# A change to a kernel

A Trainium2 kernel in raw Bass. Each change is traced through the code before it is run; then its result is given, and at the end why.

## The inputs

From the reference program:

~~~python
kernel_name = 'mk_conv_preact_d4_conv_nchw128_r4_c3ca42'
~~~

The reference program's inputs, by name, type and shape:

~~~text
x: float32 [4, 32, 16, 16]
L0_conv_w1: float32 [8, 32]
L0_conv_b1: float32 [8]
L0_conv_bn_gamma: float32 [8]
L0_conv_bn_beta: float32 [8]
L0_conv_bn_mean: float32 [8]
L0_conv_bn_var: float32 [8]
L0_conv_w2: float32 [49, 8]
L0_conv_b2: float32 [49]
L1_conv_conv1_w: float32 [32, 32, 3, 3]
L1_conv_conv1_b: float32 [32]
L1_conv_bn1_g: float32 [32]
L1_conv_bn1_b: float32 [32]
L1_conv_bn1_m: float32 [32]
L1_conv_bn1_v: float32 [32]
L1_conv_off_w: float32 [18, 32, 3, 3]
L1_conv_off_b: float32 [18]
L1_conv_dconv_w: float32 [32, 32, 3, 3]
L1_conv_dconv_b: float32 [32]
L1_conv_bn2_g: float32 [32]
L1_conv_bn2_b: float32 [32]
L1_conv_bn2_m: float32 [32]
L1_conv_bn2_v: float32 [32]
L2_conv_w_d: float32 [5, 32, 32, 1, 9]
L2_conv_w_u: float32 [5, 32, 32, 1, 9]
L2_conv_w_r: float32 [5, 32, 32, 9, 1]
L2_conv_w_l: float32 [5, 32, 32, 9, 1]
L3_conv_gn_weight: float32 [32]
L3_conv_gn_bias: float32 [32]
L3_conv_w1: float32 [64, 32]
L3_conv_b1: float32 [64]
L3_conv_w2: float32 [32, 64]
L3_conv_b2: float32 [32]
~~~

## The kernel

This version passes the check below. Parts that the changes do not touch are left out, as marked.

~~~python
from contextlib import ExitStack
import concourse.bass as bass
from concourse import mybir
F32 = mybir.dt.float32
BF16 = mybir.dt.bfloat16
ALU = mybir.AluOpType
ACT = mybir.ActivationFunctionType
AX = mybir.AxisListType
B, C, H, W = 4, 32, 16, 16
P = B * C
HW = H * W
Q = 32
RANK = 8
K7 = 7
FILTERS = RANK + 1
HALO7 = 8 + K7 - 1
ROWS7 = 11
UNITS7 = 5
HID_BANKS = (1, 2, 0, 1)
TAPS = 9
PAD = H + 2
OFFS = 2 * TAPS * B
NB = 3
STEPS = 20
LANE = 4 * H
DOTS = 4
ROUND = 12582912.0
KNN = 9
LINE = 128
LINES = 2
G = LINES * B
PARTS3 = 3 * KNN * B
SPAN = LINE * LINES
KB = KNN * B
TRIO = 3
VAR, GAMMA, BIAS, MEAN, BETA = (NB * i for i in range(5))
W1R = 5 * NB
GN_W, GN_B, FFN_B2, FFN_B1, EPS, OFF_B = (W1R + RANK * B + i for i in range(6))
NPAR = OFF_B + OFFS
C_AVG, C_PAIR, C_NORM, C_DOTS = 0, P, 2 * P, 2 * P + B
C_BASE = C_DOTS + DOTS * DOTS * B
C_IOTA = C_BASE + 2 * OFFS
NCST = C_IOTA + 16
CB_EYE, CB_NEG, CB_COUNT, CB_TAP, CB_ONE = 0, LINE, 2 * LINE, 2 * LINE + KNN * B, 2 * LINE + KNN * (B + G)
NCB = CB_ONE + LINE
W_OFF, W_DEF = 0, TAPS * OFFS
NW1 = W_DEF + TAPS * P
WARM = (9, 17, 9, 13, 1, 4)
SHIFT_BANK = 3
COLUMN_BANK = 2
HAT_GROUPS = ((0, 1), (1, 2), (2, 4), (4, 7), (7, 9))
OWN_GROUPS = 1
PAIRED_TAPS = 2
POOL_UNITS = {(6, 1)}
VECTOR_DRAINS = {27, 33, 35}
HAT_AT = {4: 2, 8: 3, 16: 4}
EARLY_STEPS = 4
BORDERS = 3
NT_ROWS = 2 * Q + B
SHIFTS = (1, PAD - 1, PAD, PAD + 1)
NEAR, FAR = 4, 4
NT_BANK, DOTS_BANK, RANK_BANK = 7, 5, 6
SPARE = TRIO * P
HALVES = (slice(0, P), slice(P, HW))
TURN_BANK = (0, 4)
IMAGE_BANK = 4
Z_BANKS = ((6, 7), (0, 1))
SUM_BANKS, SCALE_BANK = (6, 7), 2
H_BANKS, Y_BANKS = ((0, 1), (2, 3)), (4, 5)
def pieces(step):
    r = H // 2 ** (5 - step % 5)
    if step // 5 % 2:
        r = (H - r) % H
    return [(r, 0, H - r)] + ([(0, H - r, r)] if r else [])
def updates(steps):
    return sum(len(pieces(n)) for n in range(steps))
def build(nc, x_d, par_d, ident_d, taps_d, wconv_d, wa_d, wb_d, wc_d, cst_d, sel_d, sel0_d, cb_d, out_d):
    with ExitStack() as ctx:
        def sb(name, shape, dt=F32):
            return ctx.enter_context(nc.sbuf_tensor(name, shape, dt))
        def sem(name):
            return ctx.enter_context(nc.semaphore(name))
        def view(ap, *dims):
            return bass.AP(ap.tensor, ap.offset, [list(ap.ap[0])] + [list(d) for d in dims])
        ps = ctx.enter_context(nc.psum_tensor("ps", [P, 8, 512], F32))
        par = sb("par", [P, NPAR])
        ident = sb("ident", [P, P])
        cst = sb("cst", [P, NCST])
# ... lines 89 to 134 left out
        g3x = sb("g3x", [P, 3, PAD * W])
        norm32 = sb("norm32", [P, Q])
        norms0 = sb("norms0", [3 * Q, PAD * W])
        dots0 = sb("dots0", [P, 2, HW])
        lapw = sb("lapw", [P, 2 * W + LINE])
        lapn = sb("lapn", [P, LINE])
        avx = sb("avx", [P, LINES * B])
        df = sb("df", [B, 3, HW])
        mm = sb("mm", [B, 4])
        kn = sb("kn", [B, HW])
        neg = sb("neg", [B, B])
        nn = sb("nn", [P, LINES, KNN, B])
        nc_ = sb("nc_", [P, LINES, KNN, B])
        pr = sb("pr", [P, LINES, KNN, B])
        rec = sb("rec", [P, LINES * KB])
        sim = sb("sim", [P, LINES * KB + NEAR * B])
        ex = sb("ex", [P, LINES * KB])
        above = sb("above", [P, KNN - 1, LINES * KB], BF16)
        wf = sb("wf", [P, LINES, KNN, B])
        den = sb("den", [P, LINES * B])
        rden = sb("rden", [P, LINES, B])
        rdenx = sb("rdenx", [P, LINES, P])
        rb = sb("rb", [P, HW])
        prodt = sb("prodt", [P, LINES, KNN, P])
        sumt = sb("sumt", [P, LINES, TRIO, P])
        gn = sb("gn", [P, 12])
        gnout = sb("gnout", [P, HW])
        enh = sb("enh", [P, HW])
# ... lines 163 to 186 left out
        prod_v, prod_g = sem("prod_v"), sem("prod_g")
        turned, drained_a, drained_v = sem("turned"), sem("drained_a"), sem("drained_v")
        sampled, r1_ready = sem("sampled"), sem("r1_ready")
        g2_ready = sem("g2_ready")
        g1_shifted, columns_turned = sem("g1_shifted"), sem("columns_turned")
        y_laid = (sem("pair0_laid"), sem("pair1_laid"))
        z_done, band_doubled = sem("z_done"), sem("band_doubled")
        pair_updated = (sem("pair0_updated"), sem("pair1_updated"))
        rows_turned, image_turned = sem("rows_turned"), sem("image_turned")
        g3x_ready, absl_ready = sem("g3x_ready"), sem("absl_ready")
        fills_ready, lapw_ready = sem("fills_ready"), sem("lapw_ready")
        g3_ready, g3p_ready, sq_ready, map_v = sem("g3_ready"), sem("g3p_ready"), sem("sq_ready"), sem("map_v")
        g3c_ready, avg_done, avx_ready, lap_done = sem("g3c_ready"), sem("avg_done"), sem("avx_ready"), sem("lap_done")
        norms_done, norms0_ready, norms_turned = sem("norms_done"), sem("norms0_ready"), sem("norms_turned")
        dots_done, dots0_ready, dots_turned = sem("dots_done"), sem("dots0_ready"), sem("dots_turned")
        mm_ready, kn_ready = sem("mm_ready"), sem("kn_ready")
        nn_ready, rec_ready = sem("nn_ready"), sem("rec_ready")
        sim_ready, ex_ready, above_ready, rank_done = (
            sem("sim_ready"), sem("ex_ready"), sem("above_ready"), sem("rank_done"))
        gn_in, gn_paired, gn_std = sem("gn_in"), sem("gn_paired"), sem("gn_std")
        gn_ready, gnout_ready = sem("gn_ready"), sem("gnout_ready")
        wf_ready = sem("wf_ready")
        rden_ready, rdenx_ready, r_spread, rb_ready = (
            sem("rden_ready"), sem("rdenx_ready"), sem("r_spread"), sem("rb_ready"))
        p3_ready, sum_g, acc3_done = sem("p3_ready"), sem("sum_g"), sem("acc3_done")
        enh_ready, h_done, h_a, h_v = sem("enh_ready"), sem("h_done"), sem("h_a"), sem("h_v")
        ffn_done, xe_ready, y_ready = sem("ffn_done"), sem("xe_ready"), sem("y_ready")
        def group_of(k):
            return next(c for c, (k0, k1) in enumerate(HAT_GROUPS) if k0 <= k < k1)
        def hat_group(c):
            k0, k1 = HAT_GROUPS[c]
            return view(hats[:, 0, k0, 0, 0:1], (TAPS * 8 * 16, 2), (16, 8 * (k1 - k0)), (1, 16))
        def distances(c):
            k0, k1 = HAT_GROUPS[c]
            return (view(pos[:, 0, 8 * k0:8 * k0 + 1], (OFFS, 2), (1, 8 * (k1 - k0)), (0, 16)),
                    view(cst[:, C_IOTA:C_IOTA + 1], (0, 2), (0, 8 * (k1 - k0)), (1, 16)))
        def flat_group(c):
            k0, k1 = HAT_GROUPS[c]
            return view(hats[:, 0, k0, 0, 0:1], (TAPS * 8 * 16, 2), (1, 128 * (k1 - k0)))
        def turn_of(e):
            k, n = e // 4, e % 4
            return (k, n % 2, n // 2) if k < PAIRED_TAPS else (k, n // 2, n % 2)
        def turn_bank(e):
            return 1 + (e + 4) % 6
        def inner(padded):
            return padded[:, 1:1 + H, 1:1 + W]
        def rows(flat):
            return flat.rearrange("p (h w) -> p h w", w=W)
# ... lines 235 to 237 left out
        def _(sp):
            sp.dma_start(x0[:, :], x_d).then_inc(x_loaded, 16)
            sp.dma_start(par[:, :], par_d).then_inc(par_loaded, 16)
            sp.dma_start(ident[:, :], ident_d).then_inc(ident_loaded, 16)
            sp.dma_start(taps7[:, 0:4, :, :], taps_d[:, 0:4, :, :]).then_inc(taps_loaded, 16)
            sp.dma_start(sel0[:, :], sel0_d).then_inc(sel0_loaded, 16)
            sp.dma_start(taps7[:, 4:FILTERS, :, :], taps_d[:, 4:FILTERS, :, :]).then_inc(late_taps_loaded, 16)
            sp.dma_start(cst[:, :], cst_d).then_inc(cst_loaded, 16)
            sp.dma_start(wconv[:, :], wconv_d).then_inc(wa_loaded, 16)
            sp.dma_start(wa[:, 0:W_DEF], wa_d[:, 0:W_DEF]).then_inc(wa_loaded, 16)
# ... lines 248 to 257 left out
        def _(g):
            own = [0]
            def step(ins):
                own[0] += 1
                ins.then_inc(g_step, 1)
                g.wait_ge(g_step, own[0])
# ... lines 264 to 269 left out
            g.wait_ge(fold0_ready, 1)
            g.tensor_tensor(part0[:, 5, :], part0[:, 3, :], part0[:, 4, :], ALU.add).then_inc(sum0_ready, 1)
            g.wait_ge(g1_ready, 1)
            g.wait_ge(cst_loaded, 16)
# ... lines 274 to 285 left out
            def multiply(k, half):
                g.wait_ge(hats_ready, group_of(k) - OWN_GROUPS + 1)
                g.wait_ge(turned, 4 * (k - 1))
                g.tensor_tensor(
                    st[:, k % 2, half, :, :].rearrange("p b (y x) -> p b y x", x=W),
                    view(hats[:, half, k, 0, 0:1], (16, B), (1, H), (0, W)),
                    view(hats[:, half, k, B, 0:1], (16, B), (0, H), (1, W)), ALU.mult).then_inc(prod_g, 1)
# ... lines 293 to 296 left out
            for n in range(EARLY_STEPS):
                g.tensor_scalar(wband[:, n, :, :], wband[:, n, :, :], 2.0, None, ALU.mult).then_inc(early_doubled, 1)
            g.wait_ge(early_doubled, EARLY_STEPS)
            g.memset(sim[:, LINES * KB:], 0.0).then_inc(fills_ready, 1)
            step(g.memset(norm32[:, :], 0.0))
            g.tensor_copy(norm32[:, 0:B], cst[:, C_NORM:C_NORM + B]).then_inc(fills_ready, 1)
            step(g.memset(lapw[:, :], 0.0))
            g.wait_ge(ident_loaded, 16)
            g.wait_ge(fills_ready, 2)
            step(g.tensor_scalar(neg[:, :], ident[0:B, 0:B], -1.0, None, ALU.mult))
            step(g.tensor_scalar(lapw[:, W:W + LINE], ident[:, :], 4.0 / C, None, ALU.mult))
            step(g.tensor_scalar(lapn[:, :], ident[:, :], -1.0 / C, None, ALU.mult))
            for to in (0, 2 * W):
                band = lapw[:, to:to + LINE]
                step(g.tensor_tensor(band, band, lapn[:, :], ALU.add))
            for n, (to, frm) in enumerate(((W + 1, 0), (W, 1))):
                band = view(lapw[:, to:to + 1], (W, 8), (1, W - 1))
                g.tensor_tensor(band, band, view(lapn[:, frm:frm + 1], (W, 8), (1, W - 1)),
                                ALU.add).then_inc(lapw_ready, 1)
                g.wait_ge(lapw_ready, n + 1)
            g.wait_ge(g3_ready, 1)
            g.tensor_copy(view(g3x[:, 1, 0:1], (17 * W, 2), (1, W)),
                          view(g3v[:, 2, 1:2], (13 * PAD, 2), (1, W))).then_inc(g3x_ready, 1)
            g.wait_ge(g3p_ready, 3)
            for dx in (0, 2):
                g.tensor_copy(rows(g3x[:, dx, :]), g3v[:, :, dx:dx + W]).then_inc(g3x_ready, 1)
            g.wait_ge(mm_ready, 4)
            step(g.tensor_scalar(df[:, 2, :], df[:, 0, :], mm[:, 1:2], mm[:, 3:4], ALU.add, ALU.mult))
            step(g.tensor_scalar(df[:, 2, :], df[:, 2, :], 7.0, ROUND, ALU.mult, ALU.add))
            g.tensor_scalar(kn[:, :], df[:, 2, :], -(ROUND - 1.0), float(KNN), ALU.add, ALU.min).then_inc(kn_ready, 1)
            g.wait_ge(gn_ready, 1)
            g.wait_ge(kn_ready, 1)
            g.tensor_scalar(rows(gnout[:, :]), g3v[:, 1:1 + H, 1:1 + W], gn[:, 3:4], par[:, GN_B:GN_B + 1],
                            ALU.mult, ALU.add).then_inc(gnout_ready, 1)
            g.wait_ge(gnout_ready, 1)
            g.tensor_tensor(xg[:, :], x3[:, :], gnout[:, :], ALU.add).then_inc(g_step, 1)
            own[0] += 1
            for half in range(2):
                g.wait_ge(p3_ready, 2 * half + 1)
                g.tensor_tensor(sumt[:, half, :, :], prodt[:, half, 0:TRIO, :], prodt[:, half, TRIO:2 * TRIO, :],
                                ALU.add).then_inc(sum_g, 1)
            g.wait_ge(g_step, own[0])
            for n, pixels in enumerate(HALVES):
                g.wait_ge(enh_ready, n + 1)
                g.tensor_tensor(xe[:, pixels], enh[:, pixels], xg[:, pixels], ALU.add).then_inc(xe_ready, 1)
        @block.scalar
        def _(a):
            def norm_std(n):
                a.wait_ge(var_ready, n + 1)
                a.activation(std[:, n:n + 1], mv[:, n, 1:2], ACT.Sqrt,
                             bias=par[:, EPS:EPS + 1]).then_inc(std_ready, 1)
            a.wait_ge(zeros_ready, 1)
            a.activation(std[:, 4:5], zeros[:, 0:1], ACT.Sqrt).then_inc(a_step, 1)
            a.wait_ge(par_loaded, 16)
            norm_std(0)
            a.activation(bnstd[:, :], par[:, VAR:VAR + NB], ACT.Sqrt,
                         bias=par[:, EPS:EPS + 1]).then_inc(bn_std, 1)
            def zero_edge(edge):
                a.activation(edge.rearrange("p n t c -> p n (t c)"), view(zeros[0:Q, 0:1], (0, STEPS), (1, 3 * C)),
                             ACT.Copy).then_inc(band_zeroed, 1)
            zero_edge(wband[0:Q, :, TAPS:12, :])
            a.wait_ge(bn_ready, 1)
            a.wait_ge(f_done, 1)
            a.activation(f0[:, :], ps[0:Q, 0, 0:HW], ACT.Relu, bias=bnshift[0:Q, 0:1],
                         scale=bnscale[0:Q, 0:1]).then_inc(f_ready, 1)
            a.activation(fparts[0:Q, :], ps[0:Q, 0, 0:HW], ACT.Relu, bias=bnshift[0:Q, 0:1],
# ... lines 363 to 379 left out
            def hat(c):
                a.wait_ge(dist_ready, c + 1)
                a.activation(flat_group(c), flat_group(c), ACT.Abs).then_inc(absd_ready, 1)
                a.wait_ge(absd_ready, c - OWN_GROUPS + 1)
                a.activation(flat_group(c), flat_group(c), ACT.Relu, scale=-1.0, bias=1.0).then_inc(hats_ready, 1)
            for b in range(B):
                if b == 3:
# ... lines 387 to 406 left out
            a.wait_ge(sampled, 2 * TAPS)
            a.activation(r1[:, :], ps[:, 0, 0:HW], ACT.Relu, bias=bnshift[:, 2:3],
                         scale=bnscale[:, 2:3]).then_inc(r1_ready, 1)
            norm_std(2)
# ... lines 411 to 423 left out
            a.wait_ge(lap_done, 1)
            a.activation(df[:, 0, :], ps[0:B, RANK_BANK, HW:2 * HW], ACT.Abs).then_inc(absl_ready, 1)
            a.wait_ge(absl_ready, 1)
            a.activation(df[:, 1, :], df[:, 0, :], ACT.Copy, scale=-1.0).then_inc(absl_ready, 1)
            a.wait_ge(norms_turned, 1)
            a.activation(nn[:, :, :, :].rearrange("p l (y x) b -> p (l y) x b", x=3),
                         view(ps[:, NT_BANK, 0:1], (NT_ROWS, 3 * LINES), (Q, 3), (1, B)), ACT.Sqrt).then_inc(nn_ready, 1)
            a.wait_ge(dots_done, 1)
            a.activation(dots0[:, :, :].rearrange("p s n -> p (s n)"), ps[:, DOTS_BANK, :], ACT.Copy).then_inc(dots0_ready, 1)
            a.wait_ge(gn_paired, 1)
            a.activation(gn[:, 1:2], ps[:, 4, SPARE:SPARE + 1], ACT.Sqrt, bias=par[:, EPS:EPS + 1]).then_inc(gn_std, 1)
            a.wait_ge(sim_ready, 3)
            a.activation(ex[:, :], sim[:, 0:LINES * KB], ACT.Exp).then_inc(ex_ready, 1)
            a.wait_ge(rden_ready, 1)
            a.activation(rdenx[:, :, :].rearrange("p l (b c) -> p (l b) c", c=C),
                         view(rden[:, 0, 0:1], (1, LINES * B), (0, C)), ACT.Copy).then_inc(rdenx_ready, 1)
            a.wait_ge(r_spread, 1)
            a.activation(rb[:, :], ps[:, SCALE_BANK, 0:HW], ACT.Copy).then_inc(rb_ready, 1)
            for n, pixels in enumerate(HALVES):
                a.wait_ge(h_done, n + 1)
                a.activation(hff[:, 0, pixels], ps[:, H_BANKS[n][0], 0:P], ACT.Relu,
                             bias=par[:, FFN_B1:FFN_B1 + 1]).then_inc(h_a, 1)
        @block.vector
        def _(v):
            own = [0]
            def step(ins):
                own[0] += 1
                ins.then_inc(v_step, 1)
                v.wait_ge(v_step, own[0])
            def stats(n, image):
                step(v.bn_stats(st6[:, n, :], image))
                v.bn_aggr(mv[:, n, :], st6[:, n, :]).then_inc(var_ready, 1)
            def rstd_of(n):
                v.wait_ge(std_ready, n + 1)
                step(v.reciprocal(rstd[:, n:n + 1], std[:, n:n + 1]))
            def normed(n, out, image, signal):
                v.wait_ge(var_ready, n + 1)
                rstd_of(n)
                v.tensor_scalar(out, image, mv[:, n, 0:1], rstd[:, n:n + 1], ALU.subtract,
                                ALU.mult).then_inc(signal, 1)
# ... lines 464 to 474 left out
            step(v.tensor_tensor(bnrec[:, :], bnt[:, :], bnscale[:, :], ALU.mult))
            v.tensor_tensor(bnshift[:, :], bnrec[:, :], par[:, BETA:BETA + NB], ALU.add).then_inc(bn_ready, 1)
            v.wait_ge(g0_turned, 1)
            v.tensor_copy(g0t[:, :, :], ps[:, 2, 0:2 * P].rearrange("p (a b) -> p a b", a=2)).then_inc(g0t_ready, 1)
# ... lines 479 to 488 left out
            for i in range(1, UNITS7):
                n = 2 if i < UNITS7 - 1 else 1
                v.wait_ge(filt_done, i + 1)
                v.wait_ge(hid_ready, min(i + 1, 4))
                v.tensor_tensor(prod0[:, i, 0:n, :], ps[:, 3 + i, 0:n * HW].rearrange("p (a b) -> p a b", a=n),
                                hid[:, 2 * i - 1:2 * i - 1 + n, :], ALU.mult).then_inc(prod0_ready, 1)
                if i == 2:
                    v.wait_ge(prod0_ready, 3)
                    v.tensor_tensor(part0[:, 4, :], prod0[:, 2, 0, :], prod0[:, 2, 1, :],
                                    ALU.add).then_inc(fold0_ready, 1)
            v.wait_ge(prod0_ready, UNITS7 - 1)
            step(v.tensor_tensor(part0[:, 6, :], prod0[:, 3, 0, :], prod0[:, 3, 1, :], ALU.add))
# ... lines 501 to 514 left out
            v.tensor_tensor(hat_group(0), view(ps[:, 7, 0:1], (OFFS, 2), (1, 2 * B), (0, 16)),
                            base0[:, :, :, :], ALU.add).then_inc(dist_ready, 1)
            v.tensor_tensor(pos[:, :, :], ps[:, 7, 0:2 * OFFS].rearrange("p (a b) -> p a b", a=2),
                            base[:, :, :], ALU.add).then_inc(pos_ready, 1)
            def distance(c):
                dist, grid = distances(c)
                v.wait_ge(pos_ready, 1)
                v.tensor_tensor(hat_group(c), dist, grid, ALU.subtract).then_inc(dist_ready, 1)
            def own_hats(c):
                bits = flat_group(c).bitcast(mybir.dt.uint32)
                v.wait_ge(dist_ready, c + 1)
                step(v.tensor_scalar(bits, bits, 0x7FFFFFFF, None, ALU.bitwise_and))
                v.tensor_scalar(flat_group(c), flat_group(c), 1.0, 1.0, ALU.min,
                                ALU.subtract).then_inc(own_hats_ready, 1)
            def drain(e):
                k, kb, pair = turn_of(e)
                v.wait_ge(turned, e + 1)
                if k >= 2:
                    v.wait_ge(sampled, 2 * (k - 2) + kb + 1)
                v.tensor_copy(s[:, k % 2, kb, 2 * pair:2 * pair + 2, :],
                              ps[:, turn_bank(e), :].rearrange("p (a b) -> p a b", a=2)).then_inc(drained_v, 1)
            def multiply(k, half, low, count):
                c = group_of(k)
                v.wait_ge(*((own_hats_ready, c + 1) if c < OWN_GROUPS else (hats_ready, c - OWN_GROUPS + 1)))
                if k >= 2:
                    v.wait_ge(turned, 4 * (k - 1))
                v.tensor_tensor(
                    st[:, k % 2, half, low:low + count, :].rearrange("p b (y x) -> p b y x", x=W),
                    view(hats[:, half, k, low, 0:1], (16, count), (1, H), (0, W)),
                    view(hats[:, half, k, B + low, 0:1], (16, count), (0, H), (1, W)), ALU.mult).then_inc(prod_v, 1)
# ... lines 545 to 573 left out
            for n in range(STEPS):
                tens = yt if n < STEPS // 2 else ytb
                for pair in range(2):
                    v.wait_ge(z_done, 2 * n + pair + 1)
                    for frm, to, count in pieces(n):
                        lanes = view(tens[:, 2 * pair, to:to + 1], (H, 8), (1, count))
                        v.scalar_tensor_tensor(out=lanes, in0=view(ps[:, Z_BANKS[n >= STEPS // 2][pair], frm:frm + 1], (H, 8), (1, count)),
                                               scalar=0.0, in1=lanes, op0=ALU.max,
                                               op1=ALU.add).then_inc(pair_updated[pair], 1)
                if n == STEPS // 2 - 1:
                    for pair in range(2):
# ... lines 585 to 605 left out
            v.tensor_scalar(gn[:, 0:1], mv[:, 3, 1:2], rstd[:, 3:4], rstd[:, 3:4], ALU.mult,
                            ALU.mult).then_inc(gn_in, 1)
            for sign in range(2):
                v.wait_ge(absl_ready, sign + 1)
                v.tensor_reduce(mm[:, sign:sign + 1], df[:, sign, :], AX.X, ALU.max).then_inc(mm_ready, 1)
            v.wait_ge(mm_ready, 2)
            v.tensor_scalar(mm[:, 2:3], mm[:, 0:1], mm[:, 1:2], 1e-8, ALU.add, ALU.add).then_inc(mm_ready, 1)
            v.wait_ge(mm_ready, 3)
            v.reciprocal(mm[:, 3:4], mm[:, 2:3]).then_inc(mm_ready, 1)
            v.wait_ge(nn_ready, 1)
            step(v.tensor_scalar(nc_[:, :, :, :], nn[:, :, :, :], 1e-12, None, ALU.max))
            step(v.tensor_tensor(pr[:, :, :, :], nc_[:, :, :, :], view(nc_[:, 0, 4, 0:1], (KB, LINES), (0, KNN), (1, B)),
                                 ALU.mult))
            v.reciprocal(rec[:, :], pr[:, :, :, :].rearrange("p l k b -> p (l k b)")).then_inc(rec_ready, 1)
            v.wait_ge(rec_ready, 1)
            def some_k(tensor, k, count):
                return view(tensor[:, B * k:B * k + 1], (KB, LINES), (B, count), (1, B))
            v.tensor_tensor(some_k(sim, 4, 1), view(ps[:, NT_BANK, NT_ROWS + Q:NT_ROWS + Q + 1], (3 * NT_ROWS, LINES), (B, 1), (1, B)),
                            some_k(rec, 4, 1), ALU.mult).then_inc(sim_ready, 1)
            v.wait_ge(dots_turned, 1)
            v.tensor_tensor(some_k(sim, 5, DOTS), view(ps[:, 0, SPARE:SPARE + 1], (B, LINES), (512, DOTS), (1, B)),
                            some_k(rec, 5, DOTS), ALU.mult).then_inc(sim_ready, 1)
            v.tensor_tensor(some_k(sim, 0, DOTS), view(ps[:, 3, SPARE + 2 * B:SPARE + 2 * B + 1], (B, LINES), (-512, DOTS), (1, B)),
                            some_k(rec, 0, DOTS), ALU.mult).then_inc(sim_ready, 1)
            v.wait_ge(sim_ready, 3)
            v.wait_ge(fills_ready, 2)
            v.tensor_tensor(above[:, 0:NEAR, :], view(sim[:, B:B + 1], (B, NEAR), (1, LINES * KB)),
                            view(sim[:, 0:1], (0, NEAR), (1, LINES * KB)), ALU.is_gt).then_inc(above_ready, 1)
            v.tensor_tensor(view(above[:, NEAR, 0:1], (LINES * KB, FAR), (KB, LINES), (1, FAR * B)),
                            view(sim[:, B * (NEAR + 1):B * (NEAR + 1) + 1], (B, FAR), (KB, LINES), (1, FAR * B)),
                            view(sim[:, 0:1], (0, FAR), (KB, LINES), (1, FAR * B)), ALU.is_gt).then_inc(above_ready, 1)
            v.wait_ge(gn_std, 1)
            step(v.reciprocal(gn[:, 2:3], gn[:, 1:2]))
            v.tensor_tensor(gn[:, 3:4], gn[:, 2:3], par[:, GN_W:GN_W + 1], ALU.mult).then_inc(gn_ready, 1)
            v.wait_ge(ex_ready, 1)
            v.wait_ge(rank_done, 1)
            v.scalar_tensor_tensor(out=wf[:, :, :, :].rearrange("p l k b -> p (l k b)"), in0=ps[:, RANK_BANK, 0:LINES * KB],
                                   scalar=0.0, in1=ex[:, :], op0=ALU.is_lt, op1=ALU.mult).then_inc(wf_ready, 1)
            v.wait_ge(wf_ready, 1)
            def weigh(half, trio, count):
                v.tensor_tensor(view(prodt[:, half, TRIO * trio, 0:1], (TRIO * P, count), (C, TRIO * B), (1, C)),
                                view(ps[:, 3 * half + trio, 0:1], (512, count), (C, TRIO * B), (1, C)),
                                view(wf[:, half, TRIO * trio, 0:1], (TRIO * B, count), (1, TRIO * B), (0, C)),
                                ALU.mult).then_inc(p3_ready, 1)
            weigh(0, 0, 2)
            step(v.tensor_reduce(den[:, :], view(wf[:, 0, 0, 0:1], (KB, LINES), (1, B), (B, KNN)), AX.X, ALU.add))
            v.reciprocal(rden[:, :, :], den[:, :].rearrange("p (l b) -> p l b", b=B)).then_inc(rden_ready, 1)
            weigh(0, 2, 1)
            weigh(1, 0, 2)
            weigh(1, 2, 1)
            def scaled(n):
                v.wait_ge(acc3_done, n + 1)
                v.tensor_tensor(enh[:, HALVES[n]], ps[:, SUM_BANKS[n], 0:P], rb[:, HALVES[n]],
                                ALU.mult).then_inc(enh_ready, 1)
            def hidden_out(n):
                v.wait_ge(h_done, n + 1)
                v.tensor_scalar(hff[:, 1, HALVES[n]], ps[:, H_BANKS[n][1], 0:P], par[:, FFN_B1:FFN_B1 + 1], 0.0,
                                ALU.add, ALU.max).then_inc(h_v, 1)
            def result(n):
                v.wait_ge(xe_ready, n + 1)
                v.wait_ge(ffn_done, n + 1)
                v.scalar_tensor_tensor(out=y[:, HALVES[n]], in0=ps[:, Y_BANKS[n], 0:P], scalar=par[:, FFN_B2:FFN_B2 + 1],
                                       in1=xe[:, HALVES[n]], op0=ALU.add, op1=ALU.add).then_inc(y_ready, 1)
            v.wait_ge(rb_ready, 1)
            scaled(0)
            hidden_out(0)
            scaled(1)
            result(0)
            hidden_out(1)
            result(1)
        @block.tensor
        def _(t):
            def keep_warm(count, bank):
                for _ in range(count):
                    t.matmul(ps[:, bank, :], zeros[:, 0:P], zeros[:, :], start=True, stop=True)
            t.wait_ge(zeros_ready, 1)
            keep_warm(WARM[0], 7)
            t.wait_ge(ident_loaded, 16)
            t.wait_ge(par_loaded, 16)
# ... lines 685 to 687 left out
            last.then_inc(g0_turned, 1)
            t.matmul(ps[0:Q, 0, 0:HW], par[:, W1R:W1R + RANK * B], g0[:, :], start=True,
                     stop=True).then_inc(f_done, 1)
            def filters(i):
                n = 2 if i < UNITS7 - 1 else 1
                out = ps[:, 3 + i, 0:n * HW].rearrange("p (r y x) -> p r y x", r=n, x=W)
                for half in range(2):
                    lo = 3 if half == 0 else 0
                    y0 = 0 if half == 0 else H - ROWS7
                    last = t.matmul(out[:, :, y0:y0 + ROWS7, :], g0t[:, half, :],
                                    taps7[:, 2 * i:2 * i + n, lo:lo + ROWS7, :],
                                    start=(half == 0), stop=(half == 1), skip_group_check=True)
                last.then_inc(filt_done, 1)
            def spread(i):
                if i == 3:
                    t.wait_ge(hid_ready, 1)
                for j in range(2):
                    r = 2 * i + j
                    last = t.matmul(ps[:, HID_BANKS[i], HW * j:HW * j + HW], sel0[:, P * r:P * r + P], fparts[:, :],
                                    start=True, stop=True)
                last.then_inc(hid_done, 1)
# ... lines 709 to 766 left out
            def drained(e):
                v_count = sum(d <= e for d in VECTOR_DRAINS)
                if e in VECTOR_DRAINS:
                    t.wait_ge(drained_v, v_count)
                else:
                    t.wait_ge(drained_a, e + 1 - v_count)
            def products_of(k, pair):
                if k < PAIRED_TAPS:
                    t.wait_ge(prod_v, 4 * k + 2 * pair + 2)
                    return
                done = [(i, h) for i in range(PAIRED_TAPS, k + 1) for h in range(2)]
                pool = sum(u in POOL_UNITS for u in done)
                t.wait_ge(prod_v, 4 * PAIRED_TAPS + len(done) - pool)
                if (k, 0) in POOL_UNITS or (k, 1) in POOL_UNITS:
                    t.wait_ge(prod_g, pool)
            def turn_hats(e):
                k, kb, pair = turn_of(e)
                products_of(k, pair)
                if 2 <= e < 6:
                    t.wait_ge(mixed_ready, e - 1)
                if e >= 6:
                    drained(e - 6)
                for i in range(2):
                    for half in range(2):
                        last = t.transpose(ps[:, turn_bank(e), HW * i + P * half:HW * i + P * half + P],
                                           st[:, k % 2, half, 2 * pair + i, P * kb:P * kb + P], ident[:, :])
                last.then_inc(turned, 1)
            def sample(k):
                for kb in range(2):
                    for e in range(4 * k, 4 * k + 4):
                        if turn_of(e)[1] == kb:
                            drained(e)
                    for b in range(B):
                        col = TAPS * C * b + C * k
                        last = t.matmul(ps[Q * b:Q * b + Q, 0, 0:HW], mixed[:, kb, col:col + C],
                                        s[:, k % 2, kb, b, :], start=(k == 0 and kb == 0),
                                        stop=(k == TAPS - 1 and kb == 1))
                    last.then_inc(sampled, 1)
# ... lines 805 to 815 left out
            def turn_rows(pair):
                t.wait_ge(pair_updated[pair], updates(STEPS // 2))
                for n in range(16):
                    j, i = n % 4, (n + n // 4) % 4
                    last = t.matmul(ps[Q * i:Q * i + Q, TURN_BANK[pair] + j, 0:Q],
                                    ident[Q * j:Q * j + Q, Q * j:Q * j + Q],
                                    view(yt[Q * j:Q * j + Q, 2 * pair, i:i + 1], (LANE, 2), (4, 4), (H, 4)),
                                    start=True, stop=True)
                last.then_inc(rows_turned, 1)
            def turn_image(pair):
                t.wait_ge(pair_updated[pair], updates(STEPS))
                for n in range(8):
                    i, b = n % 4, 2 * pair + (n + n // 4) % 2
                    last = t.matmul(ps[Q * b:Q * b + Q, IMAGE_BANK + i, 0:LANE],
                                    ident[Q * i:Q * i + Q, Q * i:Q * i + Q], ytb[Q * i:Q * i + Q, b, :],
                                    start=True, stop=True)
                last.then_inc(image_turned, 1)
# ... lines 833 to 841 left out
            for n in range(STEPS):
# ... lines 843 to 852 left out
                for pair in range(2):
# ... lines 854 to 857 left out
                    for d in (0, -1, 1):
                        frm, to, count = max(d, 0), max(-d, 0), 4 - abs(d)
                        for low in (0, 64):
                            at = 4 * (1 - d) + low // Q
                            last = t.matmul(
# ... lines 863 to 865 left out
                                tens[:, 2 * pair:2 * pair + 2, H * frm:H * (frm + count)],
                                start=(d == 0), stop=(d == 1), skip_group_check=True)
                    last.then_inc(z_done, 1)
            for pair in range(2):
                turn_image(pair)
            def turn_patch(half, dy, dx):
                return t.transpose(ps[:, 3 * half + dy, P * dx:P * dx + P],
                                   g3x[:, dx, P * half + W * dy:P * half + W * dy + P], ident[:, :])
            keep_warm(WARM[3], 0)
            t.wait_ge(lapw_ready, 2)
            t.wait_ge(g3c_ready, 1)
            for half in range(2):
                last = t.matmul(ps[:, RANK_BANK, B * half:B * half + B], g3x[:, 1, W + P * half:W + P * half + P],
                                cst[:, C_NORM:C_NORM + B], start=True, stop=True)
            last.then_inc(avg_done, 1)
            for half, dy in ((0, 1), (1, 1), (0, 2), (1, 0)):
                turn_patch(half, dy, 1)
            t.wait_ge(sq_ready, 1)
            for dx in range(3):
                last = t.matmul(ps[Q * dx:Q * dx + Q, NT_BANK, 0:PAD * W], norm32[:, :],
                                view(maps[:, 0, dx:dx + 1], (PAD, PAD), (1, W)), start=True, stop=True)
            last.then_inc(norms_done, 1)
            t.wait_ge(avx_ready, 1)
            for half in range(2):
                last = t.matmul(ps[0:B, RANK_BANK, HW + 112 * half:HW + 112 * half + 144], avx[:, B * half:B * half + B],
                                lapw[:, W - W * half:W - W * half + 144], start=(half == 0), stop=(half == 1),
                                skip_group_check=True)
            last.then_inc(lap_done, 1)
            t.wait_ge(g3x_ready, 1)
            turn_patch(0, 0, 1)
            t.wait_ge(norms0_ready, 1)
            for half in range(2):
                for dy in range(3):
                    at, frm = NT_ROWS * (3 * half + dy), P * half + W * dy
                    last = t.transpose(ps[:, NT_BANK, at:at + NT_ROWS], norms0[0:NT_ROWS, frm:frm + P],
                                       ident[0:NT_ROWS, 0:NT_ROWS])
            last.then_inc(norms_turned, 1)
            for m, off in enumerate(SHIFTS):
                t.wait_ge(map_v, m + 1)
                last = t.matmul(ps[Q * m:Q * m + B, DOTS_BANK, :], cst[:, C_NORM:C_NORM + B],
                                view(maps[:, 1 + m, PAD + 1 - off:PAD + 2 - off], (off, 2), (PAD, H), (1, W)),
                                start=True, stop=True)
            last.then_inc(dots_done, 1)
            t.wait_ge(gn_in, 1)
            t.matmul(ps[:, 4, SPARE:SPARE + 1], cst[:, C_PAIR:C_PAIR + P], gn[:, 0:1], start=True,
                     stop=True).then_inc(gn_paired, 1)
            t.wait_ge(g3x_ready, 3)
            for dy in range(2):
                turn_patch(0, dy, 0)
                turn_patch(0, dy, 2)
            t.wait_ge(dots0_ready, 1)
            for back in range(2):
                for half in range(2):
                    for m in range(DOTS):
                        at, group = SPARE + 2 * B * back + B * half, slice(Q * m, Q * m + B)
                        last = t.transpose(ps[:, m, at:at + B], dots0[group, 1 - back, HALVES[half]],
                                           ident[group, group])
            last.then_inc(dots_turned, 1)
            t.wait_ge(gn_std, 1)
            turn_patch(1, 1, 0)
            turn_patch(1, 1, 2)
            for dx in range(3):
                turn_patch(1, 2, dx)
            t.wait_ge(mm_ready, 1)
            t.wait_ge(wc_loaded, 32)
            t.matmul(view(ps[:, RANK_BANK, 0:1], (KB, LINES), (B, KNN), (1, B)), cb[0:1, CB_ONE:CB_ONE + LINE],
                     view(cb[0:1, CB_TAP:CB_TAP + 1], (0, LINES), (G, KNN), (1, B)),
                     start=True, stop=False, skip_group_check=True)
            t.wait_ge(sim_ready, 3)
            for half, dy in ((0, 2), (1, 0)):
                turn_patch(half, dy, 0)
                turn_patch(half, dy, 2)
            keep_warm(WARM[4], 7)
            def rank(o):
                n = (KNN - o) * B
                for k, sign in ((0, CB_EYE), (o, CB_NEG)):
                    last = t.matmul(view(ps[:, RANK_BANK, B * k:B * k + 1], (KB, LINES), (1, n)), cb[:, sign:sign + LINE],
                                    view(above[:, o - 1, 0:1], (KB, LINES), (1, n)),
                                    start=False, stop=False, skip_group_check=True)
                return last
            t.wait_ge(above_ready, 1)
            for o in range(1, NEAR + 1):
                rank(o)
            t.wait_ge(above_ready, 2)
            for o in range(NEAR + 1, KNN):
                rank(o)
            t.wait_ge(kn_ready, 1)
            for half in range(2):
                last = t.matmul(ps[:, RANK_BANK, KB * half:KB * half + KB], kn[:, LINE * half:LINE * half + LINE],
                                view(neg[:, 0:1], (0, KNN), (1, B)),
                                start=False, stop=True, skip_group_check=True)
            last.then_inc(rank_done, 1)
            keep_warm(WARM[5], 7)
            def hidden(n, image, first):
                for b in range(B):
                    i, j = b // 2, b % 2
                    last = t.matmul(ps[64 * j:64 * j + 64, H_BANKS[n][i], 0:P],
                                    wc[C * b:C * b + C, P * i + 64 * j:P * i + 64 * j + 64], image[C * b:C * b + C, HALVES[n]],
                                    start=first, stop=not first, skip_group_check=True)
                return last
            def add_turned(half, term, first=False, last=False):
                return t.matmul(ps[:, SUM_BANKS[half], 0:P], term, ident[:, :], start=first, stop=last)
            def add_own(half):
                for k in range(2 * TRIO, KNN):
                    add_turned(half, prodt[:, half, k, :], first=(k == 2 * TRIO))
            def add_sums(half):
                t.wait_ge(sum_g, half + 1)
                for k in range(TRIO):
                    last = add_turned(half, sumt[:, half, k, :], last=(k == TRIO - 1))
                last.then_inc(acc3_done, 1)
            def outputs(n):
                t.wait_ge(h_a, n + 1)
                t.wait_ge(h_v, n + 1)
                for b in range(B):
                    i, j = b // 2, b % 2
                    last = t.matmul(ps[C * b:C * b + C, Y_BANKS[n], 0:P],
                                    wc[64 * j:64 * j + 64, P * (2 + i) + C * b:P * (2 + i) + C * b + C],
                                    hff[64 * j:64 * j + 64, i, HALVES[n]], start=True, stop=True)
                last.then_inc(ffn_done, 1)
            t.wait_ge(gnout_ready, 1)
            t.wait_ge(p3_ready, 1)
            hidden(0, gnout, True)
            t.wait_ge(p3_ready, 2)
            add_own(0)
            t.wait_ge(rdenx_ready, 1)
            for half in range(2):
                last = t.transpose(ps[:, SCALE_BANK, P * half:P * half + P], rdenx[:, half, :], ident[:, :])
            last.then_inc(r_spread, 1)
            add_sums(0)
            t.wait_ge(p3_ready, 4)
            add_own(1)
            t.wait_ge(rb_ready, 1)
            hidden(1, gnout, True)
            t.wait_ge(enh_ready, 1)
            hidden(0, enh, False).then_inc(h_done, 1)
            add_sums(1)
            outputs(0)
            t.wait_ge(enh_ready, 2)
            hidden(1, enh, False).then_inc(h_done, 1)
            outputs(1)
def kernel(**inputs):
    import ml_dtypes
    import numpy as np
    import concourse.bacc as bacc
    from concourse.bass_utils import run_bass_kernel_spmd
    f = {k: np.asarray(v) for k, v in inputs.items()}
    f32 = np.float32
    def per_channel(a):
        return np.tile(a, B)[:, None]
    def per_map(a):
        return np.concatenate([np.repeat(a, B), np.ones(P - RANK * B, f32)])[:, None]
    w1 = np.zeros((B, C, RANK, B), f32)
    for b in range(B):
        w1[b, :, :, b] = f['L0_conv_w1'].T
    off_b = np.repeat(f['L1_conv_off_b'], B)
    par = np.concatenate([
        np.concatenate([per_map(f['L0_conv_' + r]), per_channel(f['L1_conv_' + c1]),
                        per_channel(f['L1_conv_' + c2])], 1)
# ... lines 1024 to 1026 left out
    ] + [w1.reshape(P, RANK * B), per_channel(f['L3_conv_gn_weight']),
         per_channel(f['L3_conv_gn_bias']), per_channel(f['L3_conv_b2']),
         np.tile(f['L3_conv_b1'], 2)[:, None],
         np.full((P, 1), 1e-5, f32), np.tile(off_b, (P, 1))], 1)
    filt = np.concatenate([f['L0_conv_b2'][:, None], f['L0_conv_w2']], 1).reshape(K7, K7, FILTERS)
    taps = np.zeros((8, W, FILTERS, HALO7, W), f32)
    for n in range(8):
        for x in range(W):
            for xo in range(max(0, x - 3), min(W, x + 4)):
                taps[n, x, :, n:n + K7, xo] = filt[::-1, x - xo + 3, :].T
    off = np.zeros((B, C, TAPS, TAPS, 2, B), f32)
# ... lines 1038 to 1051 left out
    cst = np.zeros((P, NCST), f32)
# ... lines 1053 to 1058 left out
    for half in range(2):
# ... lines 1060 to 1084 left out
    args = [nc.dram_tensor(k, a.shape, F32 if a.dtype == f32 else BF16, kind="ExternalInput").ap()
            for k, a in arrays.items()]
    out = nc.dram_tensor("out", (P, HW), F32, kind="ExternalOutput").ap()
# ... lines 1088 to 1091 left out
~~~

## The check

Each version is built for the chip and then run in the instruction-level simulator with its race detector on. The run must end, and the outputs must be finite and agree with the reference within bounds. A version can fail by a data race, a semaphore race, a deadlock, NaN or inf, wrong values, a read of memory that it has not written, or a refusal by the build. The simulator fills memory that was never written with NaN and refuses most reads of bytes that still belong to an earlier tile. The race detector takes semaphore waits and drains, with what follows from them, as order. Queue order serves between TensorE's matmuls and transposes, except in the row-tile case below; on another engine it does not order a compute instruction's write after an earlier compute instruction's read, whatever the distance. It also counts as data races, when nothing orders them, two engines on one PSUM bank and 32-partition quadrant, reads included; two matmuls from different row tiles of one tiling mode into one bank and quadrant; and two Pool instructions in which different Q7 cores both read or both write the same 16 partitions, the cores being counted from each operand's start partition. A wait on an engine's compute instruction covers its earlier compute instructions. Most reads of SBUF or PSUM bytes last written under another tensor's name are refused, padding included.

## Change 1, to the kernel above

~~~diff
--- before.py
+++ after.py
@@ -45,7 +45,7 @@
 NCB = CB_ONE + LINE
 W_OFF, W_DEF = 0, TAPS * OFFS
 NW1 = W_DEF + TAPS * P
-WARM = (9, 17, 9, 13, 1, 4)
+WARM = (9, 17, 9, 13, 1)
 SHIFT_BANK = 3
 COLUMN_BANK = 2
 HAT_GROUPS = ((0, 1), (1, 2), (2, 4), (4, 7), (7, 9))
@@ -141,8 +141,8 @@
         avx = sb("avx", [P, LINES * B])
         df = sb("df", [B, 3, HW])
         mm = sb("mm", [B, 4])
-        kn = sb("kn", [B, HW])
-        neg = sb("neg", [B, B])
+        kn = sb("kn", [B, HW], BF16)
+        neg = sb("neg", [B, B], BF16)
         nn = sb("nn", [P, LINES, KNN, B])
         nc_ = sb("nc_", [P, LINES, KNN, B])
         pr = sb("pr", [P, LINES, KNN, B])
@@ -193,7 +193,7 @@
         z_done, band_doubled = sem("z_done"), sem("band_doubled")
         pair_updated = (sem("pair0_updated"), sem("pair1_updated"))
         rows_turned, image_turned = sem("rows_turned"), sem("image_turned")
-        g3x_ready, absl_ready = sem("g3x_ready"), sem("absl_ready")
+        g3x_ready, absl_ready, patches_turned = sem("g3x_ready"), sem("absl_ready"), sem("patches_turned")
         fills_ready, lapw_ready = sem("fills_ready"), sem("lapw_ready")
         g3_ready, g3p_ready, sq_ready, map_v = sem("g3_ready"), sem("g3p_ready"), sem("sq_ready"), sem("map_v")
         g3c_ready, avg_done, avx_ready, lap_done = sem("g3c_ready"), sem("avg_done"), sem("avx_ready"), sem("lap_done")
@@ -208,7 +208,7 @@
         wf_ready = sem("wf_ready")
         rden_ready, rdenx_ready, r_spread, rb_ready = (
             sem("rden_ready"), sem("rdenx_ready"), sem("r_spread"), sem("rb_ready"))
-        p3_ready, sum_g, acc3_done = sem("p3_ready"), sem("sum_g"), sem("acc3_done")
+        p3_ready, sum_g, sum_v, acc3_done = sem("p3_ready"), sem("sum_g"), sem("sum_v"), sem("acc3_done")
         enh_ready, h_done, h_a, h_v = sem("enh_ready"), sem("h_done"), sem("h_a"), sem("h_v")
         ffn_done, xe_ready, y_ready = sem("ffn_done"), sem("xe_ready"), sem("y_ready")
         def group_of(k):
@@ -323,7 +323,7 @@
             g.wait_ge(mm_ready, 4)
             step(g.tensor_scalar(df[:, 2, :], df[:, 0, :], mm[:, 1:2], mm[:, 3:4], ALU.add, ALU.mult))
             step(g.tensor_scalar(df[:, 2, :], df[:, 2, :], 7.0, ROUND, ALU.mult, ALU.add))
-            g.tensor_scalar(kn[:, :], df[:, 2, :], -(ROUND - 1.0), float(KNN), ALU.add, ALU.min).then_inc(kn_ready, 1)
+            g.tensor_scalar(kn[:, :], df[:, 2, :], -(ROUND - 1.0), None, ALU.add).then_inc(kn_ready, 1)
             g.wait_ge(gn_ready, 1)
             g.wait_ge(kn_ready, 1)
             g.tensor_scalar(rows(gnout[:, :]), g3v[:, 1:1 + H, 1:1 + W], gn[:, 3:4], par[:, GN_B:GN_B + 1],
@@ -431,7 +431,7 @@
             a.wait_ge(dots_done, 1)
             a.activation(dots0[:, :, :].rearrange("p s n -> p (s n)"), ps[:, DOTS_BANK, :], ACT.Copy).then_inc(dots0_ready, 1)
             a.wait_ge(gn_paired, 1)
-            a.activation(gn[:, 1:2], ps[:, 4, SPARE:SPARE + 1], ACT.Sqrt, bias=par[:, EPS:EPS + 1]).then_inc(gn_std, 1)
+            a.activation(gn[:, 1:2], ps[:, 5, SPARE:SPARE + 1], ACT.Sqrt, bias=par[:, EPS:EPS + 1]).then_inc(gn_std, 1)
             a.wait_ge(sim_ready, 3)
             a.activation(ex[:, :], sim[:, 0:LINES * KB], ACT.Exp).then_inc(ex_ready, 1)
             a.wait_ge(rden_ready, 1)
@@ -648,10 +648,13 @@
                                 view(wf[:, half, TRIO * trio, 0:1], (TRIO * B, count), (1, TRIO * B), (0, C)),
                                 ALU.mult).then_inc(p3_ready, 1)
             weigh(0, 0, 2)
+            v.wait_ge(patches_turned, 1)
+            weigh(0, 2, 1)
             step(v.tensor_reduce(den[:, :], view(wf[:, 0, 0, 0:1], (KB, LINES), (1, B), (B, KNN)), AX.X, ALU.add))
             v.reciprocal(rden[:, :, :], den[:, :].rearrange("p (l b) -> p l b", b=B)).then_inc(rden_ready, 1)
-            weigh(0, 2, 1)
+            v.wait_ge(patches_turned, 3)
             weigh(1, 0, 2)
+            v.wait_ge(patches_turned, 4)
             weigh(1, 2, 1)
             def scaled(n):
                 v.wait_ge(acc3_done, n + 1)
@@ -668,6 +671,8 @@
                                        in1=xe[:, HALVES[n]], op0=ALU.add, op1=ALU.add).then_inc(y_ready, 1)
             v.wait_ge(rb_ready, 1)
             scaled(0)
+            v.wait_ge(sum_g, 2)
+            v.tensor_tensor(sumt[:, 1, :, :], sumt[:, 1, :, :], prodt[:, 1, 2 * TRIO:KNN, :], ALU.add).then_inc(sum_v, 1)
             hidden_out(0)
             scaled(1)
             result(0)
@@ -878,8 +883,6 @@
                 last = t.matmul(ps[:, RANK_BANK, B * half:B * half + B], g3x[:, 1, W + P * half:W + P * half + P],
                                 cst[:, C_NORM:C_NORM + B], start=True, stop=True)
             last.then_inc(avg_done, 1)
-            for half, dy in ((0, 1), (1, 1), (0, 2), (1, 0)):
-                turn_patch(half, dy, 1)
             t.wait_ge(sq_ready, 1)
             for dx in range(3):
                 last = t.matmul(ps[Q * dx:Q * dx + Q, NT_BANK, 0:PAD * W], norm32[:, :],
@@ -891,8 +894,6 @@
                                 lapw[:, W - W * half:W - W * half + 144], start=(half == 0), stop=(half == 1),
                                 skip_group_check=True)
             last.then_inc(lap_done, 1)
-            t.wait_ge(g3x_ready, 1)
-            turn_patch(0, 0, 1)
             t.wait_ge(norms0_ready, 1)
             for half in range(2):
                 for dy in range(3):
@@ -906,13 +907,9 @@
                                 view(maps[:, 1 + m, PAD + 1 - off:PAD + 2 - off], (off, 2), (PAD, H), (1, W)),
                                 start=True, stop=True)
             last.then_inc(dots_done, 1)
-            t.wait_ge(gn_in, 1)
-            t.matmul(ps[:, 4, SPARE:SPARE + 1], cst[:, C_PAIR:C_PAIR + P], gn[:, 0:1], start=True,
-                     stop=True).then_inc(gn_paired, 1)
             t.wait_ge(g3x_ready, 3)
-            for dy in range(2):
-                turn_patch(0, dy, 0)
-                turn_patch(0, dy, 2)
+            for dy, dx in ((0, 1), (0, 0), (0, 2), (1, 1)):
+                turn_patch(0, dy, dx)
             t.wait_ge(dots0_ready, 1)
             for back in range(2):
                 for half in range(2):
@@ -921,21 +918,18 @@
                         last = t.transpose(ps[:, m, at:at + B], dots0[group, 1 - back, HALVES[half]],
                                            ident[group, group])
             last.then_inc(dots_turned, 1)
-            t.wait_ge(gn_std, 1)
-            turn_patch(1, 1, 0)
-            turn_patch(1, 1, 2)
-            for dx in range(3):
-                turn_patch(1, 2, dx)
+            t.wait_ge(gn_in, 1)
+            t.matmul(ps[:, 5, SPARE:SPARE + 1], cst[:, C_PAIR:C_PAIR + P], gn[:, 0:1], start=True,
+                     stop=True).then_inc(gn_paired, 1)
             t.wait_ge(mm_ready, 1)
             t.wait_ge(wc_loaded, 32)
             t.matmul(view(ps[:, RANK_BANK, 0:1], (KB, LINES), (B, KNN), (1, B)), cb[0:1, CB_ONE:CB_ONE + LINE],
                      view(cb[0:1, CB_TAP:CB_TAP + 1], (0, LINES), (G, KNN), (1, B)),
                      start=True, stop=False, skip_group_check=True)
+            turn_patch(1, 1, 1)
             t.wait_ge(sim_ready, 3)
-            for half, dy in ((0, 2), (1, 0)):
-                turn_patch(half, dy, 0)
-                turn_patch(half, dy, 2)
-            keep_warm(WARM[4], 7)
+            turn_patch(0, 1, 0)
+            turn_patch(0, 1, 2)
             def rank(o):
                 n = (KNN - o) * B
                 for k, sign in ((0, CB_EYE), (o, CB_NEG)):
@@ -943,19 +937,25 @@
                                     view(above[:, o - 1, 0:1], (KB, LINES), (1, n)),
                                     start=False, stop=False, skip_group_check=True)
                 return last
+            t.wait_ge(kn_ready, 1)
+            for half in range(2):
+                last = t.matmul(ps[:, RANK_BANK, KB * half:KB * half + KB], kn[:, LINE * half:LINE * half + LINE],
+                                view(neg[:, 0:1], (0, KNN), (1, B)),
+                                start=False, stop=False, skip_group_check=True)
             t.wait_ge(above_ready, 1)
             for o in range(1, NEAR + 1):
                 rank(o)
             t.wait_ge(above_ready, 2)
             for o in range(NEAR + 1, KNN):
-                rank(o)
-            t.wait_ge(kn_ready, 1)
-            for half in range(2):
-                last = t.matmul(ps[:, RANK_BANK, KB * half:KB * half + KB], kn[:, LINE * half:LINE * half + LINE],
-                                view(neg[:, 0:1], (0, KNN), (1, B)),
-                                start=False, stop=True, skip_group_check=True)
+                last = rank(o)
             last.then_inc(rank_done, 1)
-            keep_warm(WARM[5], 7)
+            for half, dy, pieces_of in ((0, 2, (1, 0, 2)), (1, 0, (1, 0, 2)), (1, 1, (0, 2)), (1, 2, (1, 0, 2))):
+                if (half, dy) == (1, 2):
+                    t.wait_ge(gn_std, 1)
+                for dx in pieces_of:
+                    last = turn_patch(half, dy, dx)
+                last.then_inc(patches_turned, 1)
+            keep_warm(WARM[4], 7)
             def hidden(n, image, first):
                 for b in range(B):
                     i, j = b // 2, b % 2
@@ -965,13 +965,9 @@
                 return last
             def add_turned(half, term, first=False, last=False):
                 return t.matmul(ps[:, SUM_BANKS[half], 0:P], term, ident[:, :], start=first, stop=last)
-            def add_own(half):
-                for k in range(2 * TRIO, KNN):
-                    add_turned(half, prodt[:, half, k, :], first=(k == 2 * TRIO))
-            def add_sums(half):
-                t.wait_ge(sum_g, half + 1)
+            def add_sums(half, first):
                 for k in range(TRIO):
-                    last = add_turned(half, sumt[:, half, k, :], last=(k == TRIO - 1))
+                    last = add_turned(half, sumt[:, half, k, :], first=(first and k == 0), last=(k == TRIO - 1))
                 last.then_inc(acc3_done, 1)
             def outputs(n):
                 t.wait_ge(h_a, n + 1)
@@ -986,19 +982,21 @@
             t.wait_ge(p3_ready, 1)
             hidden(0, gnout, True)
             t.wait_ge(p3_ready, 2)
-            add_own(0)
+            for k in range(2 * TRIO, KNN):
+                add_turned(0, prodt[:, 0, k, :], first=(k == 2 * TRIO))
+            t.wait_ge(sum_g, 1)
+            add_sums(0, False)
             t.wait_ge(rdenx_ready, 1)
             for half in range(2):
                 last = t.transpose(ps[:, SCALE_BANK, P * half:P * half + P], rdenx[:, half, :], ident[:, :])
             last.then_inc(r_spread, 1)
-            add_sums(0)
-            t.wait_ge(p3_ready, 4)
-            add_own(1)
+            t.wait_ge(p3_ready, 3)
             t.wait_ge(rb_ready, 1)
             hidden(1, gnout, True)
             t.wait_ge(enh_ready, 1)
             hidden(0, enh, False).then_inc(h_done, 1)
-            add_sums(1)
+            t.wait_ge(sum_v, 1)
+            add_sums(1, True)
             outputs(0)
             t.wait_ge(enh_ready, 2)
             hidden(1, enh, False).then_inc(h_done, 1)
~~~

### Trace

1. The diff, in order:
 - `WARM` loses index 5.
 - `kn` and `neg` become BF16.
 - Semaphores `patches_turned` and `sum_v` are added.
 - Pool's `kn` instruction drops `min(..., KNN)`.
 - The ScalarE read for `gn[:, 1:2]` moves from bank 4 to bank 5, column 384.
 - VectorE: `weigh(0, 2, 1)` moves before the `den` reduction, and waits for `patches_turned` 1, 3 and 4 are added. After `scaled(0)` come `wait_ge(sum_g, 2)` and an in-place add of `prodt[:, 1, 6:9]` into `sumt[:, 1]`.
 - TensorE: the early patch turns go and the patches are redistributed. The group norm matmul goes to bank 5, the `kn` matmuls precede `rank`, and four groups increment `patches_turned`. `add_own` goes, half 1 is summed from `sumt` only, and the `p3_ready` 4 wait becomes 3.

2. `WARM`: the remaining uses printed are `WARM[0]`, `WARM[3]` and `WARM[4]`. `keep_warm(WARM[5], 7)` is removed. No index runs out.

3. `kn` values: is the removed clamp needed? `df[:, 2]` is (|lap| + max of the negated) times 1/(range + 1e-8), hence about 0 to 1. Times 7 plus ROUND rounds to ROUND + 0..7, and subtracting ROUND − 1 gives 1..8. The clamp at 9 never acted. BF16 holds 1..8 and −1 exactly. Both matmul operands become BF16, like the `cb`/`above` matmuls, and the products add in fp32 PSUM. Pool writes `neg` under `step` and `kn` before `kn_ready`, for which TensorE waits.

4. Bank 6 accumulation. The `CB_ONE` matmul has `start=True` and covers columns 0..71; `kn` and all `rank` matmuls follow with `start=False`. `turn_patch(1, 1, 1)`, between them, writes bank 4 and so clears bits in another bank only. The sums are small integers, so order does not alter them. `rank_done` rides on the last `rank(8)` matmul. The earlier tenant of bank 6, the Laplacian, was read by ScalarE before `absl_ready`, and `mm_ready` 1 follows that.

5. Bank 5. `dots_done` fills it, ScalarE copies it out with `dots0_ready`, and TensorE waits for `dots0_ready` before the dots transposes and hence before the new group norm matmul. ScalarE reads column 384 after `gn_paired` and signals `gn_std`. The only bank 5 patches, (1, 2, dx), come after `t.wait_ge(gn_std, 1)`. No two engines meet there.

6. Banks 0..3 in the dots phase. Turned before `dots0_ready`: (0,0,1), (0,0,0), (0,0,2), (0,1,1). The dots go to columns 384..399. Until `sim_ready` 3, TensorE touches bank 5 (`gn`), bank 6 and bank 4. VectorE's reads of banks 0..3 are therefore free of writes. Afterwards (0,1,0) and (0,1,2) complete bank 1.
 The centre patches once turned early now follow `g3x_ready` 3, which subsumes the removed wait for 1.

7. Patch coverage. Before `rank_done`: banks 0 and 1 complete, and bank 4 has dx 1. After it:
 - (0,2) dx 1,0,2, bank 2, value 1.
 - (1,0) three pieces, bank 3, value 2.
 - (1,1) dx 0,2, bank 4, value 3.
 - (1,2) three pieces, bank 5, value 4.
 VectorE: `weigh(0,0,2)` reads banks 0 and 1 after `rank_done`; `weigh(0,2,1)` bank 2 after 1; `weigh(1,0,2)` banks 3 and 4 after 3; `weigh(1,2,1)` bank 5 after 4. All 18 patches are written and each wait matches.

8. `p3_ready` values: (0,0,2) → 1, (0,2,1) → 2, (1,0,2) → 3, (1,2,1) → 4. Pool waits for 1 and 3 and reads slots 0..5 of each half, which those two instructions write.
 TensorE: `hidden(0)` writes banks 0,1 after 1. `r_spread` writes bank 2 after 2. `hidden(1)` writes banks 2,3 after 3 and `rb_ready`. `outputs(0)` writes bank 4 after `h_v`. `outputs(1)` writes bank 5, which `weigh(1,2,1)` read, after `h_v`, whose instruction is later on VectorE. Bank reuse holds.

9. Deadlock? VectorE waits for `sum_g` 2; Pool needs `p3_ready` 3, already issued, and `gn_ready`, which VectorE issues before `wf`. TensorE's last patch group needs `gn_std`, which needs only `gn_paired`, earlier on TensorE. TensorE's `sum_v` wait follows `hidden(0, enh)`, and VectorE's new add needs only `acc3_done` 1, `rb_ready` and `sum_g` 2, none behind `sum_v`. There is no cycle in the printed lines.

10. The new VectorE add: `v.tensor_tensor(sumt[:, 1, :, :], sumt[:, 1, :, :], prodt[:, 1, 2 * TRIO:KNN, :], ALU.add)`. Both inputs are SBUF fp32, same quadrant, equal shapes [P, 3, P]. `sumt[:, 1]` comes from Pool's second sum, covered by `sum_g` 2. Who writes `prodt[:, 1, 6:9]`? `weigh(1, 2, 1)` on VectorE, the instruction that raises `p3_ready` to 4. Does any wait on VectorE cover its completion before this read?
 - `wait_ge(rb_ready, 1)`: ScalarE after `r_spread`. TensorE before that had waited for `p3_ready` 2, `sum_g` 1 and `rdenx_ready`. The first two lead to `weigh(0, 2, 1)` at most, the last to the `rden` reciprocal; both precede `weigh(1, 0, 2)`.
 - `wait_ge(acc3_done, 1)` in `scaled(0)`: now emitted by `add_sums(0, False)`, before TensorE's `wait_ge(p3_ready, 3)`.
 - `wait_ge(sum_g, 2)`: Pool waited for `p3_ready` 3, which covers `weigh(1, 0, 2)` and earlier, not the later `weigh(1, 2, 1)`.
 - VectorE's `patches_turned` 4 stands before the write, so it says nothing of its end.
 Nobody waits for `p3_ready` 4 any more; the old `t.wait_ge(p3_ready, 4)` guarded exactly this slot for TensorE.

11. Does VectorE queue order serve instead? Between writer and reader stands only `scaled(0)`. The Trainium skill's Vector engine page says the pipeline flush is not a data-visibility fence and that a same-engine read after write needs a semaphore; it also measured that one intervening operation removes the stale read on silicon. The check's detector, however, counts waits and drains as order and grants queue order to TensorE alone. The kernel handles the like case on Pool explicitly: `xg` is written, two sums intervene, and `g.wait_ge(g_step, own[0])` still stands before `xe` reads it. The new read has no such wait, so it is an unordered pair on the same bytes of `prodt`.

12. Half-1 arithmetic: `sumt[k]` holds slots k and k+3, plus slot k+6, which is the sum of nine. `add_sums(1, True)` starts bank 7 and stops at k = 2, after `sum_v`. Values would be right if the data were visible.

13. Weighing. Banks, counts and dtypes close. The one fault found is the read of `prodt[:, 1, 6:9]` behind VectorE's own unwaited write, and it stands on every schedule since no chain reaches `p3_ready` 4. The forecast is a data race report; the doubt left is whether the detector lets this distance pass on one engine.

Verdict before the run: it fails with a data race (chance of passing: 14 in 100).

### Result

The version failed with a data race.

~~~text
RaceCondition: Single-core race (core 0)
READ(prodt) without proper synchronization with prior op WRITE(prodt) which is DVE instruction #180, but this READ is only synchronized with DVE instructions through #179.
Prior Instruction I-703 : DVE TensorTensor wait:S[patches_turned]>=4 out=[dt.float32@prodt_set+1920:[[2304, 128], [1, 384]]] in=[dt.float32@ps_set+2560:[[4096, 128], [1, 384]], dt.float32@wf_set+60:[[72, 128], [1, 12], [0, 32]]] op=AluOpType.mult  update:S[p3_ready]++1
Current Instruction I-708 : DVE TensorTensor wait:S[sum_g]>=2 out=[dt.float32@sumt_set+384:[[768, 128], [1, 384]]] in=[dt.float32@sumt_set+384:[[768, 128], [1, 384]], dt.float32@prodt_set+1920:[[2304, 128], [1, 384]]] op=AluOpType.add  update:S[sum_v]++1
~~~

## Trying a fix

Step 10 found it. The prior write I-703 (DVE #180, `prodt_set+1920`, wait `patches_turned` 4) is `weigh(1, 2, 1)`; I-708 is the added sum, ordered only through #179. It must wait on VectorE for `p3_ready` 4, which no printed line waits for now.

~~~diff
--- before.py
+++ after.py
@@ -672,4 +672,5 @@
             v.wait_ge(rb_ready, 1)
             scaled(0)
+            v.wait_ge(p3_ready, 4)
             v.wait_ge(sum_g, 2)
             v.tensor_tensor(sumt[:, 1, :, :], sumt[:, 1, :, :], prodt[:, 1, 2 * TRIO:KNN, :], ALU.add).then_inc(sum_v, 1)
~~~

`weigh(1, 2, 1)` raises `p3_ready` to its fourth and last count, earlier on VectorE, so the new wait covers the write of slots 6 to 8 and adds no cycle. `sum_g` 2 still covers `sumt[:, 1]`, and `sum_v` carries the result to TensorE. The remaining risk is a second race that the first report hid, perhaps around the moved patches or a left-out line; the printed bank reuses hold. Chance of passing: 88 in 100.

The patched version passed the check.

The pass confirms that the wait for `p3_ready` 4 closes the race and that no second fault lay behind it in this check; the patched version was not run on a chip. It is a cure with no order to spare: the add may no longer start before `weigh(1, 2, 1)` has completed, and no part of the change is given up. The wait need not be VectorE's own for `p3_ready` 4, as the try has it: by the printed lines, Pool's wait before its second sum, raised from `p3_ready` 3 to 4, would reach the add through `sum_g` 2; that was not run.

## Why change 1 failed

The rule comes from the check's statement: queue order on VectorE does not order this read behind the engine's own write, so a wait, direct or through another engine, or a drain must reach that write's completion. In the kernel before the change, TensorE read this slot in `add_own(1)`, behind `t.wait_ge(p3_ready, 4)`.

On a chip, harm is unlikely. The Trainium skill's Vector engine page says the DRAIN does not make a same-engine read after write safe, but it measured on trn2 that one intervening DVE operation removes the stale read. Here `scaled(0)` intervenes. That measurement is no guarantee, and this kernel was not run on a chip.

The trace in hindsight. Step 10 decided it, and step 11 applied the rule that only TensorE gets queue order. The result settles the doubt left in step 13: the detector does not let one intervening instruction stand as order. Recounted, the patches are 7 before `rank_done` and 11 after, 18 in all, and the `p3_ready` values run 1 to 4 as step 8 states. The patched version keeps the BF16 `kn`, the dropped clamp, the group norm matmul in bank 5, the `patches_turned` waits and the reordered `rank` sums, so the closures of steps 3 to 8 agree with its pass; no run tested any of them alone.

To carry over. When a sum moves from TensorE to the engine that produced its inputs, and the old wait on the producer's last increment goes away, check that something before the new read still covers that write: a wait for that count, a wait on a later compute instruction of the same engine, a chain through another engine that includes one of these, or a drain. A chain through another engine may cover only the write before it.
